# A change to a kernel

A Trainium2 kernel in raw Bass. Each change is traced through the code before it is run; then its result is given, and at the end why.

## The inputs

The reference program's inputs, by name, type and shape:

~~~text
L0_attn_x: float32 [8, 1024, 256]
L0_attn_Mq: float32 [256, 512]
L0_attn_Mk: float32 [256, 512]
L0_attn_Mv: float32 [256, 256]
L0_ffn_w_gate: float32 [704, 256]
L0_ffn_w_up: float32 [704, 256]
L0_ffn_w_down: float32 [256, 704]
L1_attn_w_qkv: float32 [256, 768]
L1_attn_b_qkv: float32 [768]
L1_attn_g_q: float32 [16]
L1_attn_be_q: float32 [16]
L1_attn_g_k: float32 [16]
L1_attn_be_k: float32 [16]
L1_attn_w_proj: float32 [256, 256]
L1_attn_b_proj: float32 [256]
L1_ffn_W: float32 [256, 256]
L1_ffn_b: float32 [256]
L1_ffn_R: float32 [8, 256]
L1_ffn_A: float32 [8, 16, 256]
L1_ffn_B: float32 [8, 256, 16]
~~~

## The kernel

This version passes the check below. Parts that the changes do not touch are left out, as marked.

~~~python
from collections import namedtuple
from contextlib import ExitStack
import numpy as np
import concourse.bass as bass
from concourse import mybir
F32 = mybir.dt.float32
F16 = mybir.dt.float16
I32 = mybir.dt.int32
U32 = mybir.dt.uint32
ALU = mybir.AluOpType
ACT = mybir.ActivationFunctionType
AXX = mybir.AxisListType.X
NB = 8
NT = 8
D = 256
FI = 704
FH = FI // 2
EPS = 1e-5
EXPMASK = 0x7F800000
MAGIC = 1.5 * 2.0 ** 22
NUDGE = 1.0 - 2.0 ** -23
SAFE = 60.0
WS, AS, HS = 64.0, 16.0, 16.0
Use = namedtuple("Use", "bank n mid")
# ... lines 25 to 30 stand in the diff
        first = min(at, key=lambda x: x[:2])
        place = next(first[2], None)
        if place is None:
            at.remove(first)
        else:
            first[0] = place
def build(nc, a, out):
    with ExitStack() as ctx:
        def sb(name, shape, dt=F32):
            return ctx.enter_context(nc.sbuf_tensor(name, shape, dt))
        def sem(name):
            return ctx.enter_context(nc.semaphore(name))
# ... lines 43 to 57 left out
        half = sb("half", [128, 1])
# ... lines 59 to 73 left out
        K = 1024
        ua = region("ua", 56 * K)
        qa = ua(0, [8, 512], F16)
        qb = ua(8 * K, [8, 512], F16)
        ka = ua(16 * K, [8, 512], F16)
        vs = [ua(at * K, [8, 32]) for at in (24, 25, 54, 55)]
        sh = ua(26 * K, [16, 256], F16).rearrange("p (w l j) n -> p w l j n", w=2, l=2)
        vv = ua(46 * K, [8, 256])
        xh0 = ua(34 * K, [8, 256])
        hl0 = ua(46 * K, [4096], F16).rearrange("p (t l n) -> p t l n", t=8, l=2)
# ... lines 84 to 92 left out
        kop = ub(36 * K, [4, 1024], F16)
# ... lines 94 to 100 left out
        h_, th, hq, hT, hlh = ([[v(at + n * i, [size], dt) for i in range(k)] for v in (ub, ua)] for at, n, k, size, dt in (
            (0, 3072, 2, 768, F32), (6144, 2816, 2, FI, F32), (11776, 2816, 3, FI, F32), (20 * K, 3 * K, 2, 1536, F16),
            (26 * K, 3 * K, 2, 1536, F16)))
        hlh[1] = [ua(42 * K, [1536], F16), EA3[:, 0:768].bitcast(F16)]
        hT = [[v.rearrange("p (n c) -> p n c", c=128) for v in w] for w in hT]
        hlh = [[v.rearrange("p (l n) -> p l n", l=2) for v in w] for w in hlh]
# ... lines 107 to 132 left out
        oTa = sb("oTa", [128, 256])
# ... lines 134 to 137 left out
        LN = "0FHM"
        st, ag, var, rstd = ({s: sb(f"{n}{s}", sh_) for s in "0FHM"} for n, sh_ in (
            ("st", [128, NT, 6]), ("ag", [128, NT, 2]), ("var", [128, NT]), ("rstd", [128, NT])))
        scx, sch = ([sb(f"{n}{i}", [128, 64]) for n in ("am", "sc", "rs")] for i in "xh")
# ... lines 142 to 145 left out
        pV = ctx.enter_context(nc.psum_tensor("pV", [128, 512], F32))
# ... lines 147 to 149 left out
        r_full = [sem(f"r_full{k}") for k in range(3)]
        r_mid = [sem(f"r_mid{k}") for k in range(3)]
        r_free = [sem(f"r_free{k}") for k in range(3)]
        s0_in, max0_in, e0_in, rz_in, vs_in, pv0_in = (sem(n) for n in ("s0", "max0", "e0", "rz", "vs", "pv0"))
        o0_in = sem("o0")
        fill0 = [sem(f"fill0_{i}") for i in range(2)]
        s1_in, e1_in, pv1_in, o1_in, rc_in = (sem(n) for n in ("s1", "e1", "pv1", "o1", "rc"))
        fill1 = [sem(f"fill1_{i}") for i in range(2)]
        fill1_end = [sem(f"fill1_end{i}") for i in range(2)]
        keys_end, zeros_in, zeros_end = sem("keys_end"), sem("zeros"), sem("zeros_end")
        vone_in = sem("vone")
        keys_in, ones_in = sem("keys"), sem("ones")
        gsm, gmax, gT, ghi, glo, mrow = (sem(n) for n in ("gsm", "gmax", "gT", "ghi", "glo", "mrow"))
        stat_in = {s: sem(f"stat{s}") for s in LN}
        rstd_in = {s: sem(f"rstd{s}") for s in LN}
        xh_in = {s: sem(f"xh{s}") for s in LN}
        hi_in = {s: sem(f"hi{s}") for s in "0HM"}
        hl_in = {s: sem(f"hl{s}") for s in "0FAHM"}
        tr_in = {s: [sem(f"tr{s}{i}") for i in range(2)] for s in "0FAHM"}
        qx_in, qh_in, hz_in, hlh_in = sem("qx"), sem("qh"), sem("hz"), sem("hlh")
        trh_in = [sem(f"trh{i}") for i in range(2)]
        aT_in = sem("aT")
# ... lines 172 to 178 stand in the diff
            sem(n) for n in ("raw0", "raw1", "const", "m_in", "w_hi", "w_in", "ws", "wq", "mean", "fin"))
        wrow = [sem(f"wrow{i}") for i in range(2)]
        gbrow, half_in = sem("gbrow"), sem("half_pow")
        ring = {}
# ... lines 183 to 186 left out
        def rows(v):
            return v.rearrange("(a n) -> a n", a=1).to_broadcast([128, v.shape[0]])
        def tiles_of(v):
            return v.rearrange("(t p) d -> p t d", p=128)
# ... lines 191 to 217 left out
        def ffn_at(t, b, d=0):
            return .5 + (6.75 * t + d) * (1 if b + 1 < NB else .64)
        def last(lane):
            return placed(lambda p: -20.5 + p * 20 / 58, lane(NB - 1))
# ... lines 222 to 227 left out
        def values_of(b):
            return vaug if b + 1 < NB else vaug_end
        def ln_at(b, p):
            return 0.71 * p - 7.8 if b == 1 else p
# ... lines 232 to 238 stand in the diff
            if b == NB - 2:
                return [placed(lambda p: at_step(p, (66.5, 75.5, 79.5, 83.5, 89.5, 96, 103)), lane(b))]
            if b == NB - 1:
                return [placed(lambda p: at_step(p, (-26, -21, -18, -13.5, -11, -7.5, 2)), lane(b, 0)), placed(.5, lane(b, 1))]
# ... lines 243 to 271 left out
        def by_pairs(v):
            return v.rearrange("p (t k c) -> p t k c", t=2, k=2)
        def first(b, lane):
            return placed(lambda p: attn0_at(b, p), lane(b))
# ... lines 276 to 281 stand in the diff
            return 0 <= b < NB
        def fill1_at(b, hg):
            return 16 * (18 * b + 6 + 12 * (hg // 2))
        def norm(b, tp, n):
# ... lines 286 to 294 left out
        def _(e):
# ... lines 296 to 352 left out
            def projections(b):
# ... lines 354 to 356 left out
            def attn0(b):
                for n in range(69):
                    yield n
                    if n < 64:
                        g, c = n // 8, n % 8
                        if n % 16 == 0:
                            pair = n // 16
# ... lines 364 to 381 left out
            def outputs0(b):
                for g in range(8):
                    yield 8 * g + 12.2
                    u = take(("o0T", b, g), two=False)
                    e.wait_ge(o0_in, 8 * b + g + 1)
                    for k in range(2):
                        i = transpose(bank(u)[:, 128 * k:128 * k + 128], oTa[:, 128 * k:128 * k + 128])
                    i.then_inc(r_full[u.bank], 1)
# ... lines 390 to 430 left out
            def general(b, hg):
# ... lines 432 to 444 left out
                with e.If_cmp(reg, 0, "IS_NE"):
# ... lines 446 to 449 left out
                    for n, h in enumerate((0, 2, 1, 3)):
                        row, o = head_at(hg, h)
# ... lines 452 to 464 left out
            def attn1(b):
                for n in range(67):
                    (hg, qh), c = group_at(b, n // 8), n % 8
                    if n < 64:
# ... lines 469 to 473 left out
                        for hl in range(4):
# ... lines 475 to 478 left out
                            row, o = head_at(hg, hl)
# ... lines 480 to 615 left out
            def prep():
                for n, (_, _, rn, cols, _) in enumerate(jobs):
                    yield 4 * n + 4.4
                    e.wait_ge(wq_in, 5 * n + 5)
                    for c0 in range(0, cols, 128):
                        w = min(128, cols - c0)
                        u = take(("w", n, c0))
                        i = transpose(bank(u)[0:w, 0:rn], tqw[4 * (n % 2) + 1][0:rn, c0:c0 + w])
                        i.then_inc(r_full[u.bank], 1)
                yield 61.4
                for o in range(2):
                    e.wait_ge(wrow[o], 16 * 8)
                    for k in range(2):
                        u = take(("W", o, k))
                        transpose(bank(u)[:, 0:128], tqw[4 * o][:, k * 128:k * 128 + 128]).then_inc(r_full[u.bank], 1)
                yield 62.4
                e.wait_ge(raw1_in, 16 * 13)
                for k in range(2):
                    u = take(("A", k))
                    transpose(bank(u)[:, 0:128], small[:, k * 128:k * 128 + 128])
                    transpose(bank(u)[:, 128:136], small[0:8, 256 + k * 128:384 + k * 128]).then_inc(r_full[u.bank], 1)
                yield 63.4
                e.wait_ge(wrow[0], 16 * (8 + 16))
                for o in range(2):
                    u = take(("B", o))
                    transpose(bank(u)[:, 0:128], tqw[0][:, 256 * o:256 * o + 128]).then_inc(r_full[u.bank], 1)
# ... lines 642 to 650 left out
        def _(e):
            reg = e.alloc_register("flag_act")
            def full(key):
                u = ring[key]
                e.wait_ge(r_full[u.bank], u.n)
                return u
            def high(key, dst, scale, view):
                u = full(key)
                e.activation(dst, view(bank(u)), ACT.Copy, scale=scale).then_inc(r_mid[u.bank], 1)
            def project(b, pair, w, jp):
                if pair:
                    e.wait_ge(fill0[(pair - 1) % 2], 384 * b + 192 * ((pair - 1) // 2) + 192)
                high(("qk0", b, pair, w, jp), sh[:, w, 0, jp:jp + 2, :], 1 / WS, lambda v: v.rearrange("p (h n) -> p h n", h=2))
            def ln0(b):
                if b == 0:
                    yield 0
# ... lines 667 to 672 stand in the diff
                    e.dma_start(bproj[:, :], rows(a["L1_attn_b_proj"])).then_inc(raw1_in, 16)
                    for k in range(2):
                        e.dma_start(bval[:, k:k + 1], a["L1_attn_b_qkv"][512 + 128 * k:640 + 128 * k].rearrange(
                            "(p a) -> p a", a=1)).then_inc(raw1_in, 16)
                    e.dma_start(bmoe[:, :], rows(a["L1_ffn_b"])).then_inc(raw1_in, 16)
                    for c, name in enumerate(("g_q", "be_q", "g_k", "be_k")):
                        e.dma_start(gb[:, c:c + 1], a["L1_attn_" + name].rearrange("(a n) -> a n", a=1).to_broadcast([8, 16])).then_inc(raw1_in, 16)
                    e.dma_start(small[:, 0:256], a["L1_ffn_A"].rearrange("n r d -> (n r) d")).then_inc(raw1_in, 16)
                    e.dma_start(small[0:8, 256:512], a["L1_ffn_R"]).then_inc(raw1_in, 16)
# ... lines 682 to 687 stand in the diff
                    u = full(("v0", b, tp))
                    e.activation(vv[:, 2 * tp:2 * tp + 2, :], bank(u).rearrange("p (t n) -> p t n", t=2), ACT.Copy,
                                 scale=1 / WS).then_inc(r_free[u.bank], 1)
            def projections(b):
                for pair in range(1, 4):
                    for n, (w, jp) in enumerate(((0, 0), (0, 2), (1, 0), (1, 2))):
                        yield project_at(pair, n) + .4
                        project(b, pair, w, jp)
            def attn0(b):
                for n in range(64):
                    yield n
                    e.wait_ge(max0_in, 64 * b + n + 1)
                    if n > 3:
# ... lines 701 to 706 stand in the diff
                    if t:
                        v = ring["gu", b, t - 1, hv, 1]
                        e.wait_ge(r_free[v.bank], v.n)
                    e.activation(th[b > 0][hv][:, 0:FH], bank(u)[:, 0:FH], ACT.Tanh, scale=0.5 / WS).then_inc(r_mid[u.bank], 1)
                for t in range(NT):
# ... lines 712 to 717 stand in the diff
                    e.wait_ge(fin, 1)
                    e.reg_load(reg, flag[0:1, 0:1])
                with e.If_cmp(reg, 0, "IS_NE"):
                    e.wait_ge(gT, k + 1)
                    e.copy(nm16[:, 0, :], pS[0:32, 0:128]).then_inc(ghi, 1)
# ... lines 723 to 759 left out
            def moe_gate(b, half_=None):
# ... lines 761 to 767 left out
                t0, m = tiles_in(half_)[0], len(tiles_in(half_))
# ... lines 769 to 785 left out
            def heads_values(b):
                for t in range(NT):
                    yield qkv_at(t) + 1.75
                    u = full(("v", b, t))
                    e.activation(values_of(b)[:, t, :, 0:16], bank(u)[:, 0:256].rearrange("p (h d) -> p h d", d=16), ACT.Copy,
                                 scale=1 / WS).then_inc(r_free[u.bank], 1)
# ... lines 792 to 820 left out
            def prep():
                for n, (_, _, rn, cols, _) in enumerate(jobs):
                    yield 4 * n + 4.5
                    for c0 in range(0, cols, 128):
                        w = min(128, cols - c0)
                        high(("w", n, c0), job_to(n, c0 // 128, w)[:, 0, :], WS, lambda v: v[0:w, 0:rn])
                yield 61.5
                for o in range(2):
                    for k in range(2):
                        high(("W", o, k), wmoe[:, 0, k, 128 * o:128 * o + 128], WS, lambda v: v[:, 0:128])
                yield 62.5
                for k in range(2):
                    u = full(("A", k))
                    e.activation(wmoe[:, 0, k, 264:392], bank(u)[:, 0:128], ACT.Copy, scale=WS)
                    e.activation(wmoe[:, 0, k, 256:264], bank(u)[:, 128:136], ACT.Copy, scale=WS).then_inc(r_mid[u.bank], 1)
                yield 63.5
                for o in range(2):
                    high(("B", o), bt[:, 0, o * 128:(o + 1) * 128], WS, lambda v: v[:, 0:128])
            def prep_heads():
                yield -8.6
                e.wait_ge(raw1_in, 16 * 13)
                e.activation(wproj[:, 0, :, :], raw["proj"], ACT.Copy, scale=WS).then_inc(w_hi, 1)
                e.wait_ge(mean_in, 5)
                e.activation(wqkv[:, 0, :, :], raw["qkv"], ACT.Copy, scale=WS).then_inc(w_hi, 1)
            def lanes_x(i):
# ... lines 846 to 852 stand in the diff
        @block.vector
        def _(e):
            reg = e.alloc_register("flag_dve")
            def full(key):
                u = ring[key]
                e.wait_ge(r_full[u.bank], u.n)
                return u
            def low(key, dst, hi, scale, view):
                u = ring[key]
                e.wait_ge(r_mid[u.bank], u.mid)
                e.scalar_tensor_tensor(dst, view(bank(u)), scale, hi, ALU.mult, ALU.subtract).then_inc(r_free[u.bank], 1)
            def lows(s, b, tp, xhat, hl):
                at = slice(2 * tp, 2 * tp + 2)
                e.wait_ge(hi_in[s], 4 * b + tp + 1)
                e.tensor_tensor(hl[:, at, 1, :], xhat[:, at, :], hl[:, at, 0, :], ALU.subtract).then_inc(hl_in[s], 1)
# ... lines 868 to 870 left out
            def add_to(key, dst, scale):
                u = full(key)
                e.scalar_tensor_tensor(dst, bank(u)[:, 0:256], scale, dst, ALU.mult, ALU.add).then_inc(r_free[u.bank], 1)
            def statistics(s, b, t, xt):
                e.bn_stats(st[s][:, t, :], xt).then_inc(stat_in[s], 1)
                e.wait_ge(stat_in[s], 16 * b + 2 * t + 1)
                e.bn_aggr(ag[s][:, t, :], st[s][:, t, :]).then_inc(stat_in[s], 1)
            def normalise(s, b, t, xh, xt, n=None):
                e.wait_ge(rstd_in[s], n or 2 * b + 2)
                e.tensor_scalar(xh, xt, ag[s][:, t, 0:1], rstd[s][:, t:t + 1], ALU.subtract, ALU.mult).then_inc(xh_in[s], 1)
            def quant(done, n0, src, dst, n, tmp, scales, scale=1.0, free=(), shared=False):
                am, sc, rs = scales
                nb = n // 16
                t0, t1, t2 = tmp
                blk = lambda v: v.rearrange("p (b s) -> p b s", s=16)
                wide = lambda v: v[:, 0:nb].unsqueeze(2).to_broadcast([128, nb, 16])
                e.tensor_reduce(am[:, 0:nb], blk(src), AXX, ALU.max, apply_absolute_value=True).then_inc(done, 1)
                yield
                e.wait_ge(done, n0 + 1)
                e.tensor_scalar(sc[:, 0:nb], am[:, 0:nb], 1.0 / 6.0, 1e-12, ALU.mult, ALU.max).then_inc(done, 1)
                yield
                e.wait_ge(done, n0 + 2)
                e.reciprocal(rs[:, 0:nb], sc[:, 0:nb]).then_inc(done, 1)
                yield
                e.wait_ge(done, n0 + 3)
                e.tensor_scalar(rs[:, 0:nb], rs[:, 0:nb], NUDGE, None, ALU.mult).then_inc(done, 1)
                yield
                for w in free:
                    e.wait_ge(*w)
                e.wait_ge(done, n0 + 4)
                e.tensor_tensor(blk(t0), blk(src), wide(rs), ALU.mult).then_inc(done, 1)
                yield
                e.wait_ge(done, n0 + 5)
                e.tensor_scalar(t1.bitcast(I32), t0.bitcast(I32), EXPMASK, None, ALU.bitwise_and).then_inc(done, 1)
                yield
                e.wait_ge(done, n0 + 6)
                e.tensor_scalar(t1, t1, 1.0, MAGIC, ALU.max, ALU.mult).then_inc(done, 1)
                yield
                if not shared:
                    e.wait_ge(done, n0 + 7)
                    e.tensor_tensor(t2, t0, t1, ALU.add).then_inc(done, 1)
                    yield
                    e.wait_ge(done, n0 + 8)
                    e.tensor_tensor(t0, t2, t1, ALU.subtract).then_inc(done, 1)
                    yield
                e.wait_ge(done, n0 + 9)
                e.scalar_tensor_tensor(blk(dst), blk(t0), scale, wide(sc), ALU.mult, ALU.mult).then_inc(done, 1)
                yield
            def run(steps, n):
                for _ in range(n):
                    next(steps)
            def low_weights():
                for n, (dst, scale) in enumerate(((mv, WS), (mq, WS / 8), (mk, WS))):
                    e.wait_ge(w_hi, n + 1)
                    e.scalar_tensor_tensor(dst[:, 1, :, :], raw[("mv", "mq", "mk")[n]], scale, dst[:, 0, :, :],
                                           ALU.mult, ALU.subtract).then_inc(m_in, 1)
            def ln0(b):
                xb = x[b % 2]
                if b == 0:
                    yield 0
# ... lines 931 to 954 stand in the diff
                        yield project_at(pair, n) + 1.1
                        project(b, pair, w, jp)
            def attn0(b):
# ... lines 958 to 965 left out
                    c = n % 8
                    e.wait_ge(e0_in, 64 * b + n + 1)
                    e.reciprocal(rz[:, c:c + 1], zz[:, c:c + 1]).then_inc(rz_in, 1)
# ... lines 969 to 978 stand in the diff
            def ffn_in(b):
                xb = x[b % 2]
                for hf in range(2):
                    at = slice(4 * hf, 4 * hf + 4)
                    for t in range(4 * hf, 4 * hf + 4):
                        yield fin_at(20 * hf + t % 4)
                        u = ring["o0T", b, t]
                        e.wait_ge(r_free[u.bank], u.n)
                        statistics("F", b, t, xb[:, t, :])
                    yield fin_at(20 * hf + 6)
                    e.wait_ge(fill0[1], 384 * b + 384)
                    e.wait_ge(rstd_in["F"], 4 * b + 2 * hf + 2)
                    for t in range(4 * hf, 4 * hf + 4):
                        e.tensor_scalar(xhf[:, t, :], xb[:, t, :], ag["F"][:, t, 0:1], rstd["F"][:, t:t + 1],
                                        ALU.subtract, ALU.mult).then_inc(xh_in["F"], 1)
# ... lines 994 to 999 left out
                    steps = quant(qx_in, 22 * b + 11 * hf, xf, tq[1], 1024, (*tq, xf), scx, free=free, shared=hf == 0)
# ... lines 1001 to 1008 left out
            def ffn(b):
                ht, hh, hp, hs = (v[b > 0] for v in (th, h_, hq, hlh))
                def gated(t, hv):
                    g = ring["gu", b, t, hv, 0]
                    e.wait_ge(r_mid[g.bank], g.mid)
                    e.scalar_tensor_tensor(ht[hv][:, FH:2 * FH], ht[hv][:, 0:FH], 1.0, bank(g)[:, 0:FH],
                                           ALU.add, ALU.mult).then_inc(r_free[g.bank], 1)
                def upped(t, hv):
                    g, u = ring["gu", b, t, hv, 0], ring["gu", b, t, hv, 1]
                    if t > 1 and hv == 0:
                        e.wait_ge(hlh_in, 8 * b + t - 1)
                    full(("gu", b, t, hv, 1))
                    e.wait_ge(r_free[g.bank], g.n)
                    e.scalar_tensor_tensor(hh[t % 2][:, FH * hv:FH * hv + FH], ht[hv][:, FH:2 * FH], 0.5 / WS ** 2,
                                           bank(u)[:, 0:FH], ALU.mult, ALU.mult).then_inc(r_free[u.bank], 1)
                for t in range(NT + 1):
                    if t < NT:
                        for hv in range(2):
                            yield ffn_at(t, b, 2.2 * hv + .8)
                            gated(t, hv)
# ... lines 1029 to 1035 stand in the diff
                            e.wait_ge(r_free[u.bank], u.n)
                        run(steps, 2)
# ... lines 1038 to 1044 stand in the diff
                            yield ffn_at(t, b, 6.2)
                        add_to(("dn", b, t - 1), x[b % 2][:, t - 1, :], 1 / (WS * HS))
                        u = ring["dn", b, t - 1]
                        e.wait_ge(r_free[u.bank], u.n)
# ... lines 1049 to 1055 stand in the diff
                        if t < 2:
                            e.wait_ge(hz_in, 2 * b + t + 1)
                        e.wait_ge(qh_in, 88 * b + 11 * t + 10)
                        e.tensor_copy(hs[t % 2][:, 0, 0:FI], hrow).then_inc(qh_in, 1)
            def general(b, hg):
# ... lines 1061 to 1064 left out
                with e.If_cmp(reg, 0, "IS_NE"):
# ... lines 1066 to 1069 left out
                    e.tensor_tensor(nm16[:, 1, :], pS[0:32, 0:128], nm16[:, 0, :], ALU.subtract).then_inc(glo, 1)
# ... lines 1071 to 1237 left out
            def prep():
                for n, (_, _, rn, cols, _) in enumerate(jobs):
                    m = cols // 16
                    sw, rw = (v[0:rn, 0:m] for v in scw[n % 2])
                    yield 4 * n - 2.9
                    e.wait_ge(wrow[n % 2], 16 * (n // 2 + 1))
                    e.tensor_reduce(amw[0:rn, 0:m], tqw[4 * (n % 2)][0:rn, 0:cols].rearrange("p (b s) -> p b s", s=16), AXX, ALU.max,
                                    apply_absolute_value=True).then_inc(ws_in, 1)
                    e.wait_ge(ws_in, 5 * n + 1)
                    if n > 1:
                        e.wait_ge(wq_in, 5 * (n - 1))
                    e.tensor_scalar(sw, amw[0:rn, 0:m], 1.0 / 6.0, 1e-12, ALU.mult, ALU.max).then_inc(ws_in, 1)
                    yield 4 * n - 1.9
                    e.wait_ge(ws_in, 5 * n + 2)
                    e.reciprocal(rw, sw).then_inc(ws_in, 1)
                    e.wait_ge(ws_in, 5 * n + 3)
                    e.tensor_scalar(rw, rw, NUDGE, None, ALU.mult).then_inc(ws_in, 1)
                    yield 4 * n + .9
                    t0, t1 = (tqw[4 * (n % 2) + i][0:rn, 0:cols].bitcast(I32) for i in (2, 3))
                    e.wait_ge(wq_in, 5 * n + 1)
                    e.tensor_scalar(t1, t0, EXPMASK, None, ALU.bitwise_and).then_inc(ws_in, 1)
            def prep_heads():
                yield -8.5
                mean = at_[:, 0, :]
                wv = raw["qkv"][:, :, 0:512].rearrange("p k (g d) -> p k g d", d=16)
                bv = bqkv[:, 0:512].rearrange("p (g d) -> p g d", d=16)
                e.wait_ge(raw1_in, 16 * 13)
                e.tensor_reduce(mean[:, 0:64].rearrange("p (k g) -> p k g", k=2), wv, AXX, ALU.add).then_inc(mean_in, 1)
                e.tensor_reduce(mean[:, 64:96], bv, AXX, ALU.add).then_inc(mean_in, 1)
                e.wait_ge(mean_in, 2)
                e.tensor_scalar(mean[:, 0:96], mean[:, 0:96], -1.0 / 16, None, ALU.mult).then_inc(mean_in, 1)
                e.wait_ge(mean_in, 3)
                e.tensor_tensor(wv, wv, mean[:, 0:64].rearrange("p (k g) -> p k g", k=2).unsqueeze(3).to_broadcast([128, 2, 32, 16]),
                                ALU.add).then_inc(mean_in, 1)
                e.tensor_tensor(bv, bv, mean[:, 64:96].unsqueeze(2).to_broadcast([128, 32, 16]), ALU.add).then_inc(mean_in, 1)
                e.wait_ge(w_hi, 4)
                e.scalar_tensor_tensor(wproj[:, 1, :, :], raw["proj"], WS, wproj[:, 0, :, :], ALU.mult, ALU.subtract).then_inc(w_in, 1)
                e.wait_ge(w_hi, 5)
                e.scalar_tensor_tensor(wqkv[:, 1, :, :], raw["qkv"], WS, wqkv[:, 0, :, :], ALU.mult, ALU.subtract).then_inc(w_in, 1)
                u = ring["bias",]
                e.wait_ge(r_full[u.bank], u.n)
                e.tensor_tensor(bproj[:, :], bank(u)[:, 0:256], bproj[:, :], ALU.add).then_inc(r_free[u.bank], 1)
                e.tensor_scalar(gb[:, 0:2], gb[:, 0:2], 0.25, None, ALU.mult).then_inc(w_in, 1)
# ... lines 1281 to 1334 left out
        def _(e):
            e.memset(half[:, :], -0.5).then_inc(const_in, 1)
            e.memset(ident[:, :], 0.0).then_inc(const_in, 1)
            e.wait_ge(const_in, 2)
            e.affine_select(out=ident[:, :], in_=ident[:, :], compare_op=ALU.not_equal, fill=1.0, base=0,
                            pattern=[[-1, 128]], channel_multiplier=1).then_inc(const_in, 1)
            e.memset(halfp[:, :], 0.5).then_inc(const_in, 1)
            for n in range(8):
                e.memset(iota[:, n:n + 1], float(n)).then_inc(const_in, 1)
            e.memset(vaug[:, :, :, 16:17], 1.0 / AS).then_inc(const_in, 1)
# ... lines 1345 to 1353 stand in the diff
                    yield m + 1.8
                    c = m % 8
                    if m > 3:
                        e.wait_ge(pv0_in, 64 * b + m - 3)
                    if m == 0:
                        u = ring["v0", b, 3]
                        e.wait_ge(r_free[u.bank], u.n)
# ... lines 1361 to 1367 stand in the diff
                    e.tensor_copy(hl0[:, at, 0, :], xh0[:, at, :]).then_inc(hi_in["0"], 1)
                    yield ln_at(b, 30.6 + 2.2 * hf)
                    e.wait_ge(hi_in["0"], 2 * b + hf + 1)
                    e.tensor_tensor(hl0[:, at, 1, :], xh0[:, at, :], hl0[:, at, 0, :], ALU.subtract).then_inc(hl_in["0"], 1)
            def ffn_in(b):
                for hf in range(2):
                    at = slice(4 * hf, 4 * hf + 4)
                    yield fin_at(20 * hf + 4)
                    e.wait_ge(stat_in["F"], 16 * b + 8 * hf + 8)
                    e.tensor_scalar(var["F"][:, at], ag["F"][:, at, 1], EPS, None, ALU.add).then_inc(rstd_in["F"], 1)
                    e.wait_ge(rstd_in["F"], 4 * b + 2 * hf + 1)
                    e.tensor_tensor(rstd["F"][:, at], var["F"][:, at], half[:, 0:1].to_broadcast([128, 4]), ALU.pow).then_inc(rstd_in["F"], 1)
                    if hf == 0:
                        t0, t1 = tqa
# ... lines 1382 to 1384 left out
                        e.tensor_tensor(xf, t0, t1, ALU.add).then_inc(qx_in, 1)
                        yield fin_at(16.5)
                        e.wait_ge(qx_in, 22 * b + 8)
                        e.tensor_tensor(t0, xf, t1, ALU.subtract).then_inc(qx_in, 1)
                    yield fin_at(19.9 if hf == 0 else 39)
                    e.wait_ge(qx_in, 22 * b + 11 * hf + 11)
                    e.tensor_tensor(hlf[:, at, 1, :], (tqe if b and hf else tqa)[1].rearrange("p (t d) -> p t d", t=4), hlf[:, at, 0, :], ALU.subtract).then_inc(hl_in["F"], 1)
            def ffn(b):
                yield 2 if b + 1 < NB else 4
                e.wait_ge(pv0_in, 64 * b + 64)
# ... lines 1395 to 1400 stand in the diff
                    e.tensor_tensor(pair[:, 1, 0:FI], h_[b > 0][t % 2][:, 0:FI], pair[:, 0, 0:FI], ALU.subtract).then_inc(hlh_in, 1)
            def attn1(b):
                for k in range(8 if b + 1 < NB else 4):
                    hg, qh = group_at(b, k)
                    at, cols = slice(4 * qh, 4 * qh + 4), slice(64 * hg, 64 * hg + 64)
                    v = at_[:, k % 2, :].rearrange("p (t n) -> p t n", t=4)
                    u = ring["oT", b, k]
# ... lines 1408 to 1415 left out
                    e.wait_ge(r_free[u.bank], u.n)
                    e.tensor_copy(hla[b][:, at, 0, cols], v).then_inc(aT_in, 1)
                    e.wait_ge(aT_in, 8 * b + k + 1)
                    e.tensor_tensor(hla[b][:, at, 1, cols], v, hla[b][:, at, 0, cols], ALU.subtract).then_inc(hl_in["A"], 1)
            def lows(s, b, tp, xhat):
                at = slice(2 * tp, 2 * tp + 2)
                e.wait_ge(hi_in[s], 4 * b + tp + 1)
# ... lines 1423 to 1427 left out
            def heads(b):
                for t in range(NT):
                    xb = x[b % 2][:, t, :]
# ... lines 1431 to 1438 left out
                for t in range(NT):
                    xb = x[b % 2][:, t, :]
# ... lines 1441 to 1496 left out
            def prep_weights():
                for n, (_, _, rn, cols, _) in enumerate(jobs):
                    row, to, t0, t1 = (tqw[4 * (n % 2) + i][0:rn, 0:cols] for i in range(4))
# ... lines 1500 to 1512 left out
                    e.tensor_tensor(t0, row, t1, ALU.subtract).then_inc(wq_in, 1)
# ... lines 1514 to 1519 left out
                    e.tensor_tensor(blk(to), blk(t0), sw, ALU.mult).then_inc(wq_in, 1)
            def prep():
                yield 63.4
                e.wait_ge(w_in, 11)
                e.tensor_tensor(fl[0:1, 10:12], fl[0:1, 10:12], halfp[0:1, 0:2], ALU.pow).then_inc(half_in, 1)
            def lanes_x(i):
                return [*([placed(1.4, attn1(i - 1))] if within(i - 1) else []), *([ffn_in(i), ffn(i)] if within(i) else []),
                        *([spread("0", i + 1, ln_at(i + 1, 26.4)), ln0(i + 1)] if within(i + 1) else [])]
            def lanes_y(i):
                return [*([first(i + 1, attn0)] if within(i + 1) else []), *([placed(-6, prep()), placed(-6, prep_weights())] if i < 0 else []), *([v for lane in (moe_rstd, moe_low, moe) for v in second(i - 1, lane)] if within(i - 1) else []),
                        *([ones_end()] if i + 1 == NB else []),
                        *([spread("H", i, 1.1 if i + 1 < NB else -20.7), *(v for lane in (heads, heads_norm) for v in heads_of(i, lane))] if within(i) else [])]
            phases(lanes_x, lanes_y)
        @block.sync
# ... lines 1534 to 1553 stand in the diff
                for hf in range(2):
                    yield fin_at(19.9 if hf == 0 else 39) + .5
                    if b > 1:
                        u = ring["base", b - 2, 7]
                        e.wait_ge(r_full[u.bank], u.n)
                    e.wait_ge(hl_in["F"], 2 * b + hf + 1)
                    halves("F", b, hf, xT1, hlf)
            def ffn(b):
                for t in range(NT):
                    yield ffn_at(t, b, 7.5)
# ... lines 1564 to 1567 left out
                    e.dma_start(hT[b > 0][t % 2], hlh[b > 0][t % 2].rearrange("p l n -> p (l n)"), transpose=True).then_inc(trh_in[t % 2], 16)
# ... lines 1569 to 1578 left out
            def moe_M(b, half_=None):
                for hf in range(2) if half_ is None else (half_,) if half_ == 0 else ():
# ... lines 1581 to 1583 left out
                    e.wait_ge(hl_in["M"], 4 * b + 2 * hf + 2)
                    halves("M", b, hf, xT1, hlb if b + 1 < NB else hla[b])
            def heads_H(b):
                for hf in range(2):
# ... lines 1588 to 1591 left out
                    e.wait_ge(hl_in["H"], 4 * b + 2 * hf + 2)
                    halves("H", b, hf, xT2, head_rows(b)[1])
            def ln0(b):
                for hf in range(2):
                    yield ln_at(b, 31.4 + 2.2 * hf)
                    if b:
                        u = ring["qk0", b - 1, 3, 1, 2]
                        e.wait_ge(r_full[u.bank], u.n)
                    e.wait_ge(hl_in["0"], 2 * b + hf + 1)
                    halves("0", b, hf, xT0, hl0)
                yield ln_at(b, 59.5)
                if b == 1:
                    e.wait_ge(s0_in, 64)
# ... lines 1605 to 1619 stand in the diff
                yield 20.1 if b + 2 < NB else 66
                if b:
                    e.wait_ge(out_in, 64 * b)
                if b + 2 == NB:
                    e.wait_ge(lo1_in, 8 * NB)
                e.wait_ge(stored[b % 2], 64 * (b // 2 + 1))
                for tp in range(4):
                    if tp:
                        yield 20.1 if b + 2 < NB else 66
                    at = slice(2 * tp, 2 * tp + 2)
                    e.dma_start(x2_[b][:, at, :], tiles_of(between[b % 2])[:, at, :]).then_inc(back_in, 16)
            def moe_out(b, hf=None):
                for tp in pairs_in(hf):
                    yield 61 if hf is None else 40.5 + 2.9 * tiles_in(hf)[-1]
                    for t in (2 * tp, 2 * tp + 1):
                        u = ring["base", b, t]
                        e.wait_ge(r_free[u.bank], u.n)
                    at = slice(2 * tp, 2 * tp + 2)
                    e.dma_start(tiles_of(out[b])[:, at, :], x2_[b][:, at, :]).then_inc(out_in, 16)
# ... lines 1639 to 1652 left out
                    e.dma_start(x[b % 2][:, at, :], tiles_of(a["L0_attn_x"][b + 2])[:, at, :]).then_inc(x_in[b % 2], 16)
# ... lines 1654 to 1746 left out
            def prep():
                for n, (src, n0, rn, cols, _) in enumerate(jobs):
                    yield 4 * n - 4
                    if n > 1:
                        e.wait_ge(wq_in, 5 * (n - 1))
                    e.dma_start(tqw[4 * (n % 2)][0:rn, 0:cols], src[n0:n0 + rn, :]).then_inc(wrow[n % 2], 16)
                yield 57
                for n in range(2):
                    e.wait_ge(wq_in, 65 + 5 * n)
                    e.dma_start(tqw[4 * n][:, 0:256], a["L1_ffn_W"][128 * n:128 * n + 128, :]).then_inc(wrow[n], 16)
                yield 62
                u = ring["W", 0, 1]
                e.wait_ge(r_full[u.bank], u.n)
                for o in range(2):
                    for n in range(8):
                        e.dma_start(tqw[0][:, 256 * o + 16 * n:256 * o + 16 * n + 16], a["L1_ffn_B"][n, o * 128:(o + 1) * 128, :]).then_inc(wrow[0], 16)
                yield 63.6
                u = ring["A", 1]
                e.wait_ge(r_full[u.bank], u.n)
                for c, name in enumerate(("g_q", "be_q", "g_k", "be_k")):
                    e.dma_start(small[0:1, 16 * c:16 * c + 16], a["L1_attn_" + name].rearrange("(a n) -> a n", a=1)).then_inc(gbrow, 16)
# ... lines 1768 to 1796 left out
~~~

## The check

Each version is built for the chip and then run in the instruction-level simulator with its race detector on. The run must end, and the outputs must be finite and agree with the reference within bounds. A version can fail by a data race, a semaphore race, a deadlock, NaN or inf, wrong values, a read of memory that it has not written, or a refusal by the build. The simulator fills memory that was never written with NaN and refuses most reads of bytes that still belong to an earlier tile. The race detector takes semaphore waits and drains, with what follows from them, as order. Queue order serves between TensorE's matmuls and transposes, except in the row-tile case below; on another engine it does not order a compute instruction's write after an earlier compute instruction's read, whatever the distance. It also counts as data races, when nothing orders them, two engines on one PSUM bank and 32-partition quadrant, reads included; two matmuls from different row tiles of one tiling mode into one bank and quadrant; and two Pool instructions in which different Q7 cores both read or both write the same 16 partitions, the cores being counted from each operand's start partition. A wait on an engine's compute instruction covers its earlier compute instructions. Most reads of SBUF or PSUM bytes last written under another tensor's name are refused, padding included.

## Change 1, to the kernel above

~~~diff
--- before.py
+++ after.py
@@ -25,6 +25,7 @@
 def placed(at, lane):
     for place in lane:
         yield at(place) if callable(at) else at + place
+START = [-30, -18.25, -6.5, 5.25, 17, 28.75, 40.5, 52.25, 64]
 def weave(*lanes):
     at = [[place, k, g] for k, g in enumerate(lanes) for place in [next(g, None)] if place is not None]
     while at:
@@ -172,7 +173,7 @@
         sq_in, hs_in, hn_in, hi1_in, lo1_in = (sem(n) for n in ("sq", "hs", "hn", "hi1", "lo1"))
         spill = [sem(f"spill{i}") for i in range(2)]
         lg_in, gate_in, ex_in, gh_in, xb1_in, xb2_in = (sem(n) for n in ("lg", "gate", "ex", "gh", "xb1", "xb2"))
-        x_in = [sem(f"x_in{i}") for i in range(2)]
+        x_in, x0_in = ([sem(f"{n}_in{i}") for i in range(k)] for n, k in (("x", 2), ("x0", 4)))
         stored = [sem(f"stored{i}") for i in range(2)]
         back_in, out_in = sem("back"), sem("out")
         raw0_in, raw1_in, const_in, m_in, w_hi, w_in, ws_in, wq_in, mean_in, fin = (
@@ -232,7 +233,10 @@
         def v0_at(b, tp):
             return ln_at(b, 34.3 + 2.2 * tp) if b else 57 + tp
         def attn0_at(b, p):
-            return -30 + p * 94 / 64 if b == 1 and p < 64 else p
+            if b != 1 or p >= 64:
+                return p
+            n = max(0, int(p // 8))
+            return START[n] + (p - 8 * n) / 8 * (START[n + 1] - START[n])
         def fin_at(n):
             return -23.0 + 0.9 * n if n < 20 else 3.3 + .8 * (n - 20)
         def second(b, lane):
@@ -276,6 +280,15 @@
         def phases(lanes_x, lanes_y):
             weave(*(placed(129.5 * i + at, lane) for i in range(-1, NB + 1) for at, lanes in ((0, lanes_x), (65.5, lanes_y))
                     for lane in lanes(i)))
+        def fill(e, b, pair, w):
+            for jp in (0, 2):
+                u = ring["qk0", b, pair, w, jp]
+                e.wait_ge(r_free[u.bank], u.n)
+            o = 256 * (pair % 2)
+            rows_of = ((ka, 0, 0), (ka, 64, 1)) if w else ((qa, 0, 0), (qa, 64, 0), (qb, 0, 1), (qb, 64, 1))
+            for par in range(2):
+                for dst, r0, l in rows_of:
+                    e.dma_start(dst[r0:r0 + 64, par::2, o:o + 256], sh[64 * par:64 * par + 64, w, l, :, :]).then_inc(fill0[pair % 2], 16)
         def head_at(hg, h):
             return 64 * (h % 2), 2 * (hg % 2) + h // 2
         def within(b):
@@ -667,6 +680,10 @@
                     e.wait_ge(raw0_in, 48)
                     for n, (dst, scale) in enumerate(((mv, WS), (mq, WS / 8), (mk, WS))):
                         e.activation(dst[:, 0, :, :], raw[("mv", "mq", "mk")[n]], ACT.Copy, scale=scale).then_inc(w_hi, 1)
+                    for hf in range(2):
+                        at = slice(4 * hf, 4 * hf + 4)
+                        e.wait_ge(xh_in["0"], 4 * hf + 4)
+                        e.copy(hl0[:, at, 0, :], xh0[:, at, :]).then_inc(hi_in["0"], 1)
                     e.dma_start(raw["qkv"], r2(a["L1_attn_w_qkv"])).then_inc(raw1_in, 16)
                     e.dma_start(raw["proj"], r2(a["L1_attn_w_proj"])).then_inc(raw1_in, 16)
                     e.dma_start(bqkv[:, :], rows(a["L1_attn_b_qkv"][0:512])).then_inc(raw1_in, 16)
@@ -682,6 +699,9 @@
                 for n, (w, jp) in enumerate(((0, 0), (0, 2), (1, 0), (1, 2))):
                     yield ln_at(b, 43.4 + 4 * n) + .1
                     project(b, 0, w, jp)
+                if b == 0:
+                    yield 59.5
+                    fill(e, b, 0, 1)
             def ln0_values(b):
                 for tp in range(4):
                     yield v0_at(b, tp) + .1
@@ -701,6 +721,13 @@
                         e.wait_ge(pv0_in, 64 * b + n - 3)
                     e.activation(EA[n % 4], pS[:, 1024 * (n % 2):1024 * (n % 2) + 1024], ACT.Exp,
                                  bias=nmaxa[:, n % 32:n % 32 + 1], accum_out=zz[:, n % 8:n % 8 + 1]).then_inc(e0_in, 1)
+            def outputs0(b):
+                for g in range(8 if b < 2 else 0):
+                    yield 8 * g + 11.15
+                    e.wait_ge(pv0_in, 64 * b + 8 * g + 8)
+                    if g:
+                        full(("o0T", b, g - 1))
+                    e.copy(oTa[:, :], pV[:, 0:256]).then_inc(o0_in, 1)
             def ffn(b):
                 def gate(t, hv):
                     u = full(("gu", b, t, hv, 0))
@@ -712,6 +739,14 @@
                     for hv in range(2):
                         yield ffn_at(t, b, 2.2 * hv + .2)
                         gate(t, hv)
+                    if b == 0:
+                        yield ffn_at(t, b, 6.4)
+                        if t > 1:
+                            e.wait_ge(trh_in[t % 2], 16 * (t // 2))
+                        if t < 2:
+                            e.wait_ge(hz_in, t + 1)
+                        e.wait_ge(qh_in, 11 * t + 10)
+                        e.copy(hlh[0][t % 2][:, 0, 0:FI], h_[0][t % 2][:, 0:FI]).then_inc(qh_in, 1)
             def general(b, hg):
                 k = 4 * b + hg
                 if k == 0:
@@ -846,7 +881,7 @@
                 return [*([placed(1.4, attn1(i - 1))] if within(i - 1) else []), *([ffn(i)] if within(i) else []),
                         *([ln0(i + 1), ln0_values(i + 1)] if within(i + 1) else [])]
             def lanes_y(i):
-                return [*([first(i + 1, attn0), first(i + 1, projections)] if within(i + 1) else []), *([placed(-6, prep()), prep_heads()] if i < 0 else []),
+                return [*([first(i + 1, attn0), first(i + 1, outputs0), first(i + 1, projections)] if within(i + 1) else []), *([placed(-6, prep()), prep_heads()] if i < 0 else []),
                         *([v for lane in ((moe_rt, moe_gate) if i < NB - 1 else (moe_gate,) if i < NB else (moe_end, moe_gate)) for v in second(i - 1, lane)] if within(i - 1) else []),
                         *([v for lane in (heads, heads_norm, heads_values, heads_T) for v in heads_of(i, lane)] if within(i) else [])]
             phases(lanes_x, lanes_y)
@@ -931,24 +966,28 @@
                     e.memset(pV[:, :], 0.0)
                 for t in range(NT):
                     yield ln_at(b, 20.15 + .8 * t)
-                    if t == 0:
-                        e.wait_ge(x_in[b % 2], 16 + 64 * (b // 2))
+                    if b == 0 and t % 2 == 0:
+                        e.wait_ge(x0_in[t // 2], 16)
+                    elif t == 0:
+                        e.wait_ge(x_in[b % 2], 64 * ((b + 1) // 2))
                     statistics("0", b, t, xb[:, t, :])
                 for tp in range(4):
                     yield ln_at(b, 28.2 + tp)
                     if b > 1:
                         e.wait_ge(hl_in["F"], 2 * b)
                     for t in range(2 * tp, 2 * tp + 2):
-                        normalise("0", b, t, xh0[:, t, :], xb[:, t, :])
-                    if b == 0 and tp == 1:
-                        low_weights()
+                        normalise("0", b, t, xh0[:, t, :], xb[:, t, :], 2 * b + 4 if b else 2 * (t // 4) + 2)
+                    if b == 0 and tp % 2:
+                        at = slice(2 * tp - 2, 2 * tp + 2)
+                        e.wait_ge(hi_in["0"], (tp + 1) // 2)
+                        e.tensor_tensor(hl0[:, at, 1, :], xh0[:, at, :], hl0[:, at, 0, :], ALU.subtract).then_inc(hl_in["0"], 1)
+                if b == 0:
+                    low_weights()
+                    for row in (32, 96):
+                        e.memset(kop[row:row + 18, :, :], 1.0).then_inc(ones_in, 1)
                 for n, (w, jp) in enumerate(((0, 0), (0, 2), (1, 0), (1, 2))):
                     yield ln_at(b, 43.4 + 4 * n) + .8
                     project(b, 0, w, jp)
-                if b == 0:
-                    yield 62
-                    for row in (32, 96):
-                        e.memset(kop[row:row + 18, :, :], 1.0).then_inc(ones_in, 1)
             def projections(b):
                 for pair in range(1, 4):
                     for n, (w, jp) in enumerate(((0, 0), (0, 2), (1, 0), (1, 2))):
@@ -969,10 +1008,11 @@
             def outputs0(b):
                 for g in range(8):
                     yield 8 * g + 11.15
-                    e.wait_ge(pv0_in, 64 * b + 8 * g + 8)
-                    if g:
-                        full(("o0T", b, g - 1))
-                    e.tensor_copy(oTa[:, :], pV[:, 0:256]).then_inc(o0_in, 1)
+                    if b > 1:
+                        e.wait_ge(pv0_in, 64 * b + 8 * g + 8)
+                        if g:
+                            full(("o0T", b, g - 1))
+                        e.tensor_copy(oTa[:, :], pV[:, 0:256]).then_inc(o0_in, 1)
                     yield 8 * g + 12.35
                     u = full(("o0T", b, g))
                     e.tensor_tensor(x[b % 2][:, g, :], x[b % 2][:, g, :], bank(u)[:, 0:256], ALU.add).then_inc(r_free[u.bank], 1)
@@ -1029,7 +1069,7 @@
                             yield ffn_at(t, b, 2.2 * hv + 1.8)
                             upped(t, hv)
                         hrow = hh[t % 2][:, 0:FI]
-                        steps = quant(qh_in, 88 * b + 11 * t, hrow, hrow, FI, hp, sch, scale=HS)
+                        steps = quant(qh_in, 88 * b + 11 * t, hrow, hrow, FI, hp, sch, scale=HS, shared=b == 0)
                         yield ffn_at(t, b, 4.4)
                         for hv in range(2):
                             u = ring["gu", b, t, hv, 1]
@@ -1038,7 +1078,7 @@
                         yield ffn_at(t, b, 5)
                         run(steps, 3)
                         yield ffn_at(t, b, 5.8)
-                        run(steps, 3)
+                        run(steps, 3 if b else 2)
                     if t:
                         yield ffn_at(t, b, 6.1)
                         if t == NT:
@@ -1049,7 +1089,9 @@
                         statistics("H", b, t - 1, x[b % 2][:, t - 1, :])
                     if t < NT:
                         yield ffn_at(t, b, 6.3)
-                        run(steps, 2)
+                        run(steps, 2 if b else 1)
+                        if b == 0:
+                            continue
                         yield ffn_at(t, b, 6.4)
                         if t > 1:
                             e.wait_ge(trh_in[t % 2], 16 * (4 * b + t // 2))
@@ -1345,9 +1387,19 @@
             e.memset(wd[:, :, 5, :], 0.0).then_inc(const_in, 1)
             def spread(s, b, at):
                 yield at
+                n = 2 * b + 2 * (s == "0" and b > 0)
+                if s == "0" and b == 0:
+                    for hf in range(2):
+                        half_rows = slice(4 * hf, 4 * hf + 4)
+                        e.wait_ge(stat_in[s], 8 * hf + 8)
+                        e.tensor_scalar(var[s][:, half_rows], ag[s][:, half_rows, 1], EPS, None, ALU.add).then_inc(rstd_in[s], 1)
+                        e.wait_ge(rstd_in[s], 2 * hf + 1)
+                        e.tensor_tensor(rstd[s][:, half_rows], var[s][:, half_rows], half[:, 0:1].to_broadcast([128, 4]),
+                                        ALU.pow).then_inc(rstd_in[s], 1)
+                    return
                 e.wait_ge(stat_in[s], 16 * b + 16)
                 e.tensor_scalar(var[s][:, :], ag[s][:, :, 1], EPS, None, ALU.add).then_inc(rstd_in[s], 1)
-                e.wait_ge(rstd_in[s], 2 * b + 1)
+                e.wait_ge(rstd_in[s], n + 1)
                 e.tensor_tensor(rstd[s][:, :], var[s][:, :], half[:, 0:1].to_broadcast([128, NT]), ALU.pow).then_inc(rstd_in[s], 1)
             def attn0(b):
                 for m in range(64):
@@ -1361,7 +1413,7 @@
                     e.wait_ge(rz_in, 64 * b + m + 1)
                     e.tensor_tensor(vs[m % 4], vv[:, :, 32 * c:32 * c + 32], rz[:, c:c + 1].unsqueeze(2).to_broadcast([128, 8, 32]), ALU.mult).then_inc(vs_in, 1)
             def ln0(b):
-                for hf in range(2):
+                for hf in range(2 if b else 0):
                     at = slice(4 * hf, 4 * hf + 4)
                     yield ln_at(b, 30.2 + 2.2 * hf)
                     e.wait_ge(xh_in["0"], 8 * b + 4 * hf + 4)
@@ -1395,6 +1447,13 @@
                 for v in hlh[b > 0]:
                     e.memset(v[:, :, FI:768], 0.0).then_inc(hz_in, 1)
                 for t in range(NT):
+                    if b == 0:
+                        yield ffn_at(t, b, 6)
+                        t0, t1, t2 = hq[0]
+                        e.wait_ge(qh_in, 11 * t + 7)
+                        e.tensor_tensor(t2, t0, t1, ALU.add).then_inc(qh_in, 1)
+                        e.wait_ge(qh_in, 11 * t + 8)
+                        e.tensor_tensor(t0, t2, t1, ALU.subtract).then_inc(qh_in, 1)
                     yield ffn_at(t, b, 7)
                     e.wait_ge(qh_in, 88 * b + 11 * t + 11)
                     pair = hlh[b > 0][t % 2]
@@ -1534,20 +1593,12 @@
         def _(e):
             reg = e.alloc_register("flag_sp")
             def load_x(b):
-                e.dma_start(x[b % 2][:, :, :], tiles_of(a["L0_attn_x"][b])).then_inc(x_in[b % 2], 16)
+                for t in range(0, NT, 2):
+                    e.dma_start(x[b % 2][:, t:t + 2, :], tiles_of(a["L0_attn_x"][b])[:, t:t + 2, :]).then_inc(x_in[b % 2] if b else x0_in[t // 2], 16)
             load_x(0)
             for n in ("mv", "mq", "mk"):
                 e.dma_start(raw[n], r2(a["L0_attn_M" + n[1]])).then_inc(raw0_in, 16)
             load_x(1)
-            def fill(b, pair, w):
-                for jp in (0, 2):
-                    u = ring["qk0", b, pair, w, jp]
-                    e.wait_ge(r_free[u.bank], u.n)
-                o = 256 * (pair % 2)
-                rows_of = ((ka, 0, 0), (ka, 64, 1)) if w else ((qa, 0, 0), (qa, 64, 0), (qb, 0, 1), (qb, 64, 1))
-                for par in range(2):
-                    for dst, r0, l in rows_of:
-                        e.dma_start(dst[r0:r0 + 64, par::2, o:o + 256], sh[64 * par:64 * par + 64, w, l, :, :]).then_inc(fill0[pair % 2], 16)
             def halves(s, b, hf, xT, pairs):
                 e.dma_start(half_of(xT, hf), half_of(pairs, hf), transpose=True).then_inc(tr_in[s][hf], 16)
             def ffn_in(b):
@@ -1605,15 +1656,15 @@
                 elif b:
                     u = ring["dn", b - 1, 7]
                     e.wait_ge(r_full[u.bank], u.n)
-                for w in range(2):
-                    fill(b, 0, w)
+                for w in range(2 if b else 1):
+                    fill(e, b, 0, w)
             def projections(b):
                 for pair in range(1, 4):
                     for w in range(2):
                         yield project_at(pair, 2 * w + 1) + 1.6
                         if w == 0 and pair > 1:
                             e.wait_ge(s0_in, 64 * b + 16 * (pair - 1))
-                        fill(b, pair, w)
+                        fill(e, b, pair, w)
             def moe_in(b):
                 if b + 1 == NB:
                     return
~~~

### Trace

1. Hunks in order.
 - `START` table; `attn0_at` rewritten over it.
 - `x0_in`: four new semaphores.
 - `fill` moves to shared scope and takes `e` (qa, qb, ka, sh, fill0).
 - ACT `ln0`, b=0: two `e.copy` into hl0 high halves (`hi_in["0"]`), and `fill(e, 0, 0, 1)` at 59.5.
 - ACT `outputs0` for b<2: pV to oTa, `o0_in`.
 - ACT `ffn`, b=0: copies h_ to hlh (`qh_in`).
 - DVE `ln0`: x waits, rstd counts, hl0 low halves, later `low_weights`, earlier kop memset.
 - DVE `outputs0`, `ffn`: work given up.
 - Pool `spread`, `ln0`, `ffn`: rstd by halves, hl0 skipped for b=0, magic add and subtract for b=0.
 - SP: `load_x` in four DMAs; fills of b=0 pair 0 reduced to w=0.

2. `START` steps by 11.75 throughout, and 94/64*8 = 11.75. p=11.15: n=1, -18.25 + 3.15/8*11.75 = -13.62; the old form gives -30+16.38 = -13.62. Negative p takes n=0 and gives -30+1.46875p, also as before. Placement is unchanged.

3. x loads. b=0: each pair of tiles adds 16 to its own `x0_in[t//2]`, and DVE waits at t=0,2,4,6, so each odd tile is covered. `load_x(1)` gives `x_in[1]` = 64. Later blocks add 16 per pair, 64 per block. Waits are `64 * ((b + 1) // 2)`: b=1 64, b=2 64 (x_in[0] holds only block 2), b=3 128, b=7 256 (blocks 1, 3, 5, 7). Every wait asks for the whole sum, so no partial DMA count is used.

4. rstd. b=0: Pool waits stat 8, increments to 1, waits 1, pow to 2; then stat 16, 3, 4. DVE waits `2 * (t // 4) + 2` = 2 or 4. b=1: n=4, wait 5, pow to 6; DVE waits 2b+4 = 6. b=7: n=16, end 18, wait 18. Other streams keep n=2b. Stat 8 is four tiles times two increments, all by DVE. It closes.

5. hl0, b=0. Could ACT and DVE wait on each other? ACT waits xh 4; DVE normalises tp=0,1 (4 increments), then waits hi 1. ACT copies, waits xh 8; DVE normalises tp=2,3, then waits hi 2. The w_hi increments precede all of this on ACT. Pool's rstd needs DVE statistics only. No cycle. hi_in and hl_in end at 2; for b=1 Pool waits `2*b+hf+1` = 3, matching. The low half reads xh0 after ACT has waited on xh_in, so DVE's own writes are ordered too. The raw1 DMAs are now issued after the copies, but nothing those copies need uses raw1.

6. `fill` on ACT. w=1 issues four DMAs = 64; SP issues eight = 128; sum 192. The project wait `384*b + 192*((pair-1)//2) + 192` is 192 for pair 1: the full sum from both queues. Pair 2's fills add to the same semaphore, but SP waits `s0_in` 16 first, which follows PE's use of pair 0. ACT waits r_free of both w=1 keys: DVE's low halves, which themselves waited on ACT's high halves, so sh[w=1] is complete. DVE's last low half is at 56.2, before ACT's 59.5.

7. ACT `outputs0`. `e.copy(oTa, pV[:, 0:256])` is a legal ScalarE PSUM read within one bank. It waits pv0 for group g. Does oTa get overwritten while PE reads? For g>0 `full(("o0T", b, g-1))` closes that. For b=1, g=0, pv0_in 72 is incremented by PE after the transposes of (0,7), and TensorE matmuls complete in order. For b=2 DVE waited on o0T(1,7) itself in its add. o0_in counts 8 per block, the handover from ACT to DVE lying behind PE's wait for 16. PE's guard before it rewrites pV is in omitted lines; it goes by o0_in or what follows, and the producer's meaning is unchanged.

8. Can ACT block PE? The copy sits at 8g+11.15, after exp 8g+11. PE has 69 steps, so PV of m=8g+7 is probably at step 8g+12 or before. Scores for 8g+12 need the two-deep pS half freed by exp 8g+10, already issued. For g=7 exp 63 is issued before 67.15. In prep, PE stands at -65.6+4n and ACT at -65.5+4n; the ACT gap runs from -52.85+8g to -52+8g, and neither value (2.4 and 2.5 modulo 4) falls in it. Head and project placements for b=1 are omitted; a dependence inside that short gap is possible but not shown.

9. `ffn`, b=0, quant. Shared steps yield 8 times; the runs are 2+3+2+1 = 8. DVE reaches 11t+7, Pool waits 11t+7, adds (8), waits 8, subtracts (9), DVE waits 9 and scales (10), ACT waits 10 and copies (11), Pool waits 11. For t=7 this ends at 88, the base of b=1. The Pool operands hq[0] are three FI-wide SBUF tiles, the same as DVE's `hp`.

10. The first reduce of tile t+1 increments qh_in with no wait of its own. Could it replace ACT's 11th increment and satisfy Pool early? Before it, `gated(t+1, 0)` waits r_mid of ACT's gate(t+1, 0). On ACT that gate is at 6.75(t+1)+.7, the copy of t at 6.75t+6.9, so the copy comes first. A wait on the gate covers it: the Trainium skill's ScalarE queue is strict FIFO, and the check counts earlier instructions as covered. No semaphore race.

11. Buffers in the same place. h_[t%2] is rewritten by `upped(t+2)` after hlh_in ≥ t+1, which follows Pool's wait for ACT's copy. t0 and t1 are rewritten after DVE's wait for 9; Pool's t2 is ordered by its qh_in wait. ACT waits trh_in `16*(t//2)` before rewriting hlh and hz_in for the padding. Each matches the DVE form at b=0, and `continue` skips only DVE's copy. Pool order at 6, then 7, agrees with DVE at 5.8 and 6.3 and ACT at 6.4.

12. kop memset, moved from 62 to just after `low_weights`. kop is ub 36K to 44K. The FFN b=0 tiles in ub end at 32K. The old place, -67.5, was already inside the weight preparation that starts near -73, and ones had to survive that, so tqw cannot lie on these rows. Do raw mv/mq/mk or raw qkv/proj lie there? Their addresses are in omitted lines; an overlap would be a race, since DVE does not wait on m_in. Nothing printed shows one. Among printed tensors none overlaps.

13. hl0 (46K to 54K) shares bytes with vv; vv is written by ACT only after v0's matmul, which follows the transpose of hl0. Closed as in step 5's chain.

14. Weighing. Every printed count agrees, and the handovers among ACT, DVE and Pool are chained. The riskiest new access is ACT's qh_in increment against DVE's next reduce, closed by `e.wait_ge(r_mid[g.bank], g.mid)` in `gated`. What remains is the kop memset's unseen neighbours and ACT's early stand in `outputs0`. The forecast is a pass.

Verdict before the run: it passes the check (chance of passing: 73 in 100).

### Result

The version passed the check.

## Why change 1 passed

A near version failed with a semaphore race:

~~~text
SemaphoreRace: DVE (I-62930) waits for semaphore $189 x_in0 >= 16, which can be met by SP (I-77890) (incremented it to 16) and also by SP (I-77893) (incremented it to 64): on hardware the wait may pass after either.
~~~

From that version to this one:

~~~diff
--- before.py
+++ after.py
@@ -174,5 +174,5 @@
         spill = [sem(f"spill{i}") for i in range(2)]
         lg_in, gate_in, ex_in, gh_in, xb1_in, xb2_in = (sem(n) for n in ("lg", "gate", "ex", "gh", "xb1", "xb2"))
-        x_in = [sem(f"x_in{i}") for i in range(2)]
+        x_in, x0_in = ([sem(f"{n}_in{i}") for i in range(k)] for n, k in (("x", 2), ("x0", 4)))
         stored = [sem(f"stored{i}") for i in range(2)]
         back_in, out_in = sem("back"), sem("out")
@@ -968,7 +968,7 @@
                     yield ln_at(b, 20.15 + .8 * t)
                     if b == 0 and t % 2 == 0:
-                        e.wait_ge(x_in[0], 8 * t + 16)
+                        e.wait_ge(x0_in[t // 2], 16)
                     elif t == 0:
-                        e.wait_ge(x_in[b % 2], 64 + 64 * (b // 2))
+                        e.wait_ge(x_in[b % 2], 64 * ((b + 1) // 2))
                     statistics("0", b, t, xb[:, t, :])
                 for tp in range(4):
@@ -1595,5 +1595,5 @@
             def load_x(b):
                 for t in range(0, NT, 2):
-                    e.dma_start(x[b % 2][:, t:t + 2, :], tiles_of(a["L0_attn_x"][b])[:, t:t + 2, :]).then_inc(x_in[b % 2], 16)
+                    e.dma_start(x[b % 2][:, t:t + 2, :], tiles_of(a["L0_attn_x"][b])[:, t:t + 2, :]).then_inc(x_in[b % 2] if b else x0_in[t // 2], 16)
             load_x(0)
             for n in ("mv", "mq", "mk"):
~~~

The easiest place to break is the split of `load_x` into four DMAs per block, because DVE now starts on tiles 0 and 1 before the rest has landed. For block 0, `.then_inc(x_in[b % 2] if b else x0_in[t // 2], 16)` gives each DMA its own semaphore. `e.wait_ge(x0_in[t // 2], 16)` can then be met only by the DMA that carries tiles t and t+1. Later blocks wait for `64 * ((b + 1) // 2)`, the whole sum of the DMAs issued so far on that semaphore, so no subset meets it.

The near version put all four DMAs of block 0 on `x_in[0]` and waited for `8 * t + 16`, that is 16, 32, 48 and 64. The message names the wait for 16 and two SP instructions that can meet it: I-77890, and I-77893, which took the count to 64. They are likely the first and the fourth of these DMAs.

The rule comes from the message and from the Trainium skill's page "DMA: Bandwidth & Descriptors". DMAs from one queue need not complete in order, and engine completions of several DMAs can together fill a count on a shared semaphore. A wait for 16 there does not show that tiles 0 and 1 have landed. The effect of the near version on a chip was not run.

The trace in hindsight. The forecast was right. Step 3 decided it: it found a separate semaphore per pair in block 0 and whole sums (64, 64, 128, 256) afterwards, and concluded that "no partial DMA count is used", the very fault of the near version. Step 7 left PE's guard on pV, step 8 the placements for b=1, and step 12 the addresses of the `raw` tensors to omitted lines; the pass settles those doubts for the simulator only. Step 14 named the `qh_in` handover as the riskiest access, while the near run broke at the x loads that step 3 had closed.

To carry over. When one load is split into several DMAs so that the consumer can start early, check that each partial wait has a semaphore only its own DMA increments, or that every increment on its semaphore that the wait does not count is ordered after the wait or after the increments that it counts.
